# A change to a kernel

A Trainium2 kernel in raw Bass. Each change is traced through the code before it is run; then its result is given, and at the end why.

## The inputs

The reference program's inputs, by name, type and shape:

~~~text
x: float32 [4, 512, 512]
ctx_2048: float32 [4, 512, 512]
mask_BxS2_bk0: bool [4, 512]
L0_attn_in_proj_w: float32 [2320, 512]
L0_attn_out_proj_w: float32 [512, 1024]
L0_attn_D: float32 [16]
L0_attn_dt_bias: float32 [16]
L0_attn_A_log: float32 [16]
L0_attn_bnorm_w: float32 [128]
L0_attn_cnorm_w: float32 [128]
L0_attn_ln_w: float32 [512]
L0_attn_ln_b: float32 [512]
L0_ffn_W_r: float32 [512, 1]
L0_ffn_b_r: float32 [1]
L0_ffn_W1: float32 [512, 2048]
L0_ffn_b1: float32 [2048]
L0_ffn_W2: float32 [2048, 512]
L0_ffn_b2: float32 [512]
L0_ffn_position_ids: int32 [4, 1024]
L0_ffn_cache_position: int32 [1024]
L1_attn_weight_qkv: float32 [768, 512]
L1_attn_weight_proj: float32 [512, 512]
L1_ffn_w1: float32 [1408, 512]
L1_ffn_w2: float32 [512, 1408]
L1_ffn_w3: float32 [1408, 512]
~~~

## The kernel

This version passes the check below. Parts that the changes do not touch are left out, as marked.

~~~python
from contextlib import ExitStack
import numpy as np
import concourse.bass as bass
from concourse import mybir
F32 = mybir.dt.float32
F32R = mybir.dt.float32r
BF16 = mybir.dt.bfloat16
F8 = mybir.dt.float8e4
U32 = mybir.dt.uint32
U8 = mybir.dt.uint8
ALU = mybir.AluOpType
ACT = mybir.ActivationFunctionType
AX = mybir.AxisListType
SIZE = {F32: 4, F32R: 4, BF16: 2, U8: 1, F8: 1}
P = 128
BATCH, SEQ, D = 4, 512, 512
NT = BATCH * SEQ // P
TPB = SEQ // P
KD = D // P
EPS = 1e-5
DI, DS, NH, HD = 1024, 128, 16, 64
DPROJ = 2 * DI + 2 * DS + NH
# ... lines 23 to 39 left out
HANDED_ON = {"squared": ("bc_squared", NT), "d_mean": ("bc_turned", NT), "e_mean": ("bcT_ready", NT),
             "f_mean": ("pair_done", NT), "e_centred": ("cb_ready", NT), "e_back": ("xs_ready", 2 * NT), "f_centred": ("sums_done", NT),
# ... lines 42 to 48 stand in the diff
def behind(n, lags):
    return [n - lag if 0 <= n - lag < NT else None for lag in range(lags)]
class Waits:
    def __init__(self, engine, sig):
        self.engine, self.sig, self.seen = engine, sig, {}
    def wait_ge(self, name, count):
        if self.seen.get(name, 0) < count:
            self.engine.wait_ge(self.sig(name), count + HANDED_ON.get(name, (name, 0))[1])
            self.seen[name] = count
# ... lines 58 to 63 left out
class Banks:
    def __init__(self, banks, held):
        self.banks, self.held, self.now = banks, held, 0.0
        self.free = dict.fromkeys(range(len(banks)), 0.0)
        self.of, self.let_go = {}, {}
    def claim(self, w, key, name, count):
        at = min(self.free, key=self.free.get)
        if at in self.let_go:
            w.wait_ge(*self.let_go[at])
        self.let_go[at] = (name, count)
        self.of[key] = self.banks[at]
        long, after = self.held[key[0]]
        self.now += long
        self.free[at] = self.now + after
        return self.banks[at]
    def use(self, some):
        self.free = dict.fromkeys(some, self.now)
class Region:
    def __init__(self, nc, start, end):
        self.nc, self.at, self.end = nc, start, end
    def room(self, shape, dt):
        size = SIZE[dt]
        for extent in shape[1:]:
            size *= extent
        return -(-size // 32) * 32
    def one(self, name, shape, dt=F32):
        at, self.at = self.at, self.at + self.room(shape, dt)
        assert self.at <= self.end, (name, self.at, self.end)
        return self.nc.alloc_sbuf_tensor_at(name, list(shape), dt, offset=at)
    def ring(self, name, count, shape, dt=F32):
        return [self.one(f"{name}_{n}", shape, dt) for n in range(count)]
def decoder_kernel(nc, x_in, ctx_in, ctxT_in, mask_in, win_in, wout_in, d_in, dtb_in, alog_in, bw_in, cw_in,
                   lnw_in, lnb_in, wr_in, br_in, w1_in, b1_in, w2_in, b2_in, wqkv_in, wproj_in,
                   f1_in, f2_in, f3_in, out):
    with ExitStack() as top:
        signals = {}
        def sig(name):
            name = HANDED_ON.get(name, (name, 0))[0]
            if name not in signals:
                signals[name] = top.enter_context(nc.semaphore(name))
            return signals[name]
        banks = Banks([top.enter_context(nc.psum_tensor(f"bank{i}", [P, 512], F32)) for i in range(8)], {
            "un": (0.5, 4.5), "proj0": (1.5, 7), "proj_x": (2.8, 2), "proj_z": (2.8, 3), "bcT": (0.3, 2.5),
            "sums": (0.6, 2), "cum": (0.2, 2), "pair": (0.3, 2), "decay": (0.6, 2.5), "off": (0.9, 3), "y": (1.8, 3), "state": (0.9, 3),
            "yT": (0.5, 7.5), "out": (5.5, 2), "u": (0.5, 2.5), "scores": (3.5, 3), "p": (0.5, 3), "read": (2.6, 3),
            "row": (0.6, 2), "pos": (0.5, 2), "rows": (5, 3), "place": (0.5, 2), "acc": (0, 0), "up": (2.8, 2),
            "scatter": (0.9, 2), "du": (0.5, 3), "qkv": (2.1, 2), "o": (0.5, 2), "attended": (3.5, 2), "eu": (0.5, 2), "limits": (0.3, 12), "total": (0.3, 5),
# ... lines 111 to 114 left out
        ident, ones = fixed.one("ident", [P, P]), fixed.one("ones", [P, 1])
        mhalf = fixed.one("mhalf", [P, 8])
        b_sum = fixed.one("b_sum", [P, NT])
        ph = Region(nc, fixed.at, top_end)
# ... lines 119 to 152 left out
        cuts = [(2 * DI, DPROJ), (DI, DI + 512), (DI + 512, 2 * DI), (0, 512), (512, DI)]
# ... lines 154 to 171 left out
        def heads(ap, a, b):
            return ap[:, a:b].unsqueeze(2).broadcast_to([P, b - a, HD])
        def by_head(ap):
            return ap.rearrange("p (h d) -> p h d", d=HD)
        def order_of(m):
            b, c = divmod(m, TPB)
            return 3 * b + c - 1, 3 * b + c
        rt = Region(nc, fixed.at, top_end)
        gathered_hi, gathered_lo = (rt.one(n, [P, KD, BATCH * SLOTS], F32R) for n in ("gathered_hi", "gathered_lo"))
        place_start = rt.at
# ... lines 182 to 194 stand in the diff
        rt.at += KD * HID
        first_stage = Region(nc, rt.at, top_end).one("first_stage", [P, KD * HID])
# ... lines 197 to 201 left out
        chunk_place = Region(nc, chunks_start, top_end)
        wchunk = [chunk_place.ring(f"wchunk{m}", WCHUNKS, [P, D]) for m in range(2)]
        qtmp_start = chunks_start - 2 * SEQ * SIZE[F32]
        qtmp = Region(nc, qtmp_start, chunks_start).one("qtmp", [P, 2 * SEQ])
        ph = Region(nc, rt.at, qtmp_start)
# ... lines 207 to 228 stand in the diff
        c_h = ph.ring("c_h", 2, [P, BATCH * SLOTS])
        hT_hi, hT_lo = (ph.ring(n, 2, [P, BATCH * SLOTS], F32R) for n in ("hT_hi", "hT_lo"))
# ... lines 231 to 236 left out
        blk_place = Region(nc, blk_start, wqkv_start)
# ... lines 238 to 292 left out
        PRODS, PVS, ADDS = [0], [0], [0]
# ... lines 294 to 302 left out
        squared, squared_at = [0], {}
# ... lines 304 to 309 left out
        def tensor_program(e):
            w = Waits(e, sig)
            def product(bank, pairs, start=True, stop=True):
                for n, (a, b) in enumerate(pairs):
                    made = e.matmul(bank, a, b, start=start and n == 0, stop=stop and n == len(pairs) - 1)
                return made
            def thrice(a_hi, a_lo, b_hi, b_lo):
                return [(a_hi, b_hi), (a_hi, b_lo), (a_lo, b_hi)]
            def turn(bank, src, n, idn):
                for k in range(n):
                    made = e.transpose(bank[:, k * P:(k + 1) * P], src[:, k * P:(k + 1) * P], idn[:])
                return made
# ... lines 322 to 357 left out
            def pair(m):
                bank = banks.claim(w, ("pair", m), "cb_ready", m + 1)
                w.wait_ge("bcT_ready", m + 1)
                e.matmul(bank[:, 0:P], cb[:], cT[:], start=True, stop=True).then_inc(sig("pair_done"), 1)
# ... lines 362 to 397 left out
            def turn_y(k, n):
                bank = banks.claim(w, ("yT", k, n), "yT_lo", 2 * k + n + 1)
                w.wait_ge("y_gated", 2 * k + n + 1)
                turn(bank, y[k % 2][:, n * 512:(n + 1) * 512], 4, ident).then_inc(sig("y_turned"), 1)
            def mix_out(k):
                bank = banks.claim(w, ("out", k), "x_mixed", k + 1)
                w.wait_ge("win_lo", NP)
                w.wait_ge("yT_lo", 2 * k + 2)
# ... lines 406 to 411 stand in the diff
            project(0, 2)
            project(0, 3)
# ... lines 414 to 416 left out
            for i in range(1, NT + 2):
                m, k = i - 1, i - 2
                new, mix, old = i < NT, m < NT, 0 <= k
                if new:
                    project(i, 0)
                if mix:
                    turn_bc(m)
                    sums(m)
# ... lines 425 to 436 stand in the diff
                if mix:
                    decay(m, 2)
                    off_product(m, 0)
                if old:
                    turn_y(k, 1)
                if mix:
                    y_product(m, 0)
                if new:
                    project(i, 3)
                if mix:
                    decay(m, 3)
                if new:
                    running(i)
                    project(i, 4)
# ... lines 451 to 472 stand in the diff
                turn(bank, sc[i % 3], TPB, ident).then_inc(sig("p_turned"), 1)
            def recall(i):
                b = i // TPB
                bank = banks.claim(w, ("read", i), "x_recalled", i + 1)
                w.wait_ge("pT_lo", i + 1)
                for k in range(TPB):
                    w.wait_ge("ctx_lo", 2 * b + k // 2 + 1)
                    cols = slice(k * P, (k + 1) * P)
                    made = product(bank[:], thrice(pT_hi[i % 2][:, cols], pT_lo[:, cols], ctx_hi[:, k, :],
                                                   ctx_lo[b % 2][:, k, :]), start=k == 0, stop=k == TPB - 1)
                made.then_inc(sig("recalled"), 1)
            def turn_limits(n):
                b, c = divmod(n, TPB)
                if c:
                    return
                bank = banks.claim(w, ("limits", b), "scale_step", 3 * b + 1)
                w.wait_ge("consts", 2)
                w.wait_ge("limits_made", b + 1)
                e.transpose(bank[0:KD * KD, 0:P], bscale[:, b, 0, :], ident[:]).then_inc(sig("limits_turned"), 1)
            def spread_tops(n):
                b, c = divmod(n, TPB)
                if c:
                    return
                w.wait_ge("tops_made", b + 1)
                e.transpose(banks.of["limits", b][:, P:P + KD * KD], tops[0:KD * KD, b:b + 1].broadcast_to([KD * KD, P]),
                            ident[0:KD * KD, 0:KD * KD]).then_inc(sig("limits_turned"), 1)
# ... lines 499 to 508 left out
            def positions(n):
# ... lines 510 to 516 left out
                e.matmul(bank[:, 0:TPB], ones[:].broadcast_to([P, P]), route[b][:, 5, :], start=False, stop=True).then_inc(
                    sig("route_turn"), 1)
            def gather(n):
# ... lines 520 to 524 left out
                for k in range(KD):
                    made = product(bank[:, k * P:(k + 1) * P],
                                   [(u3[b % 2][:, c, k * P:(k + 1) * P], pick[:, c, :]) for c in range(TPB)])
                made.then_inc(sig("route_turn"), 1)
            def turn_pick(n):
                b, c = divmod(n, TPB)
                if c < TPB - 1:
# ... lines 532 to 538 stand in the diff
                if t2 is not None:
                    turn_p(t2)
# ... lines 541 to 547 stand in the diff
                if t2 is not None:
                    spread_tops(t2)
                if t0 is not None:
                    turn_u(t0)
# ... lines 552 to 557 left out
            def ffn_up(f):
# ... lines 559 to 566 left out
                product(bank[:], pairs).then_inc(sig("up_done"), 1)
# ... lines 568 to 671 left out
        def vector_program(e):
# ... lines 673 to 738 left out
                e.tensor_tensor(cb[:], banks.of["pair", m][:, 0:P], upto_r[:].bitcast(F32), ALU.mult).then_inc(sig("cb_ready"), 1)
# ... lines 740 to 784 left out
                e.tensor_tensor(part, part, zs[m % 2][:, cols], ALU.mult).then_inc(sig("y_gated"), 1)
# ... lines 786 to 799 left out
            def add_state(m):
                b, c = divmod(m, TPB)
                if c == TPB - 1:
                    return
                _, si = order_of(m)
                for n in range(2):
                    bank, part = banks.of["state", m, n], state[:, n * 512:(n + 1) * 512]
                    w.wait_ge("state_done", 2 * si + n + 1)
                    if c:
                        w.wait_ge("state_decayed", 2 * b + c)
                        e.tensor_tensor(part, part, bank[:], ALU.add).then_inc(sig("state_ready"), 1)
                    else:
                        if b:
                            w.wait_ge("off_done", 6 * b)
                        e.tensor_copy(part, bank[:]).then_inc(sig("state_ready"), 1)
# ... lines 815 to 819 left out
            def add_mixed(k):
                w.wait_ge("x_scaled", k + 1)
# ... lines 822 to 827 stand in the diff
            scale_un(0)
# ... lines 829 to 831 left out
            e.tensor_reduce(eye_h[:], ident[:].rearrange("p (b h) -> p h b", h=NH // 2), AX.X, ALU.add)
            e.tensor_reduce(band[:], ident[:].rearrange("p (b h) -> p b h", h=NH // 2), AX.X, ALU.add).then_inc(
                sig("mixer_consts"), 1)
            w.wait_ge("mixer_consts", 2)
            e.tensor_reduce(signs[:], band[:].rearrange("p (b s) -> p s b", s=2), AX.X, ALU.add).then_inc(
# ... lines 837 to 853 left out
            for i in range(1, NT + 2):
                m, k = i - 1, i - 2
                new, mix, old = i < NT, m < NT, 0 <= k
                if i + 1 < NT:
# ... lines 858 to 863 stand in the diff
                    dt_raw(i)
                    scale_bc(i)
                if mix:
                    mask_pair(m)
                if i + 1 < NT:
                    scale_un(i + 1)
# ... lines 870 to 875 stand in the diff
                    low_yT(k, 0)
                if mix:
# ... lines 878 to 880 left out
                if mix:
# ... lines 882 to 897 left out
                if mix:
                    scale_off(m, 1)
                if new:
                    spread_cum(i, 0)
                    spread_cum(i, 1)
                if mix:
                    gate_y(m, 1)
                    decay_state(m)
# ... lines 906 to 914 stand in the diff
                if n:
# ... lines 916 to 922 left out
                e.tensor_tensor(val, val, tmp, ALU.add).then_inc(sig("vector_step"), 1)
                w.wait_ge("vector_step", own.next())
                e.tensor_tensor(val, val, tmp, ALU.subtract).then_inc(sig(done), 1)
            def mask_scores(i):
                b, s = i // TPB, sm[i % 3]
                w.wait_ge("hidden", b + 1)
# ... lines 929 to 935 stand in the diff
                e.tensor_scalar(s[:, 2:3], s[:, 0:1], -1e29, None, ALU.is_lt).then_inc(sig("bias_ready"), 1)
            def invert_sum(i):
# ... lines 938 to 940 left out
                e.tensor_tensor(s[:, 4:5], s[:, 3:4], s[:, 2:3], ALU.add).then_inc(sig("sm_step"), 1)
# ... lines 942 to 949 left out
            def low_ctx(n, half):
# ... lines 951 to 954 left out
                w.wait_ge("ctx_hi", 2 * b + half + 1)
                e.tensor_tensor(ctx_lo[b % 2][:, rows, :], ctx[b % 2][:, rows, :], ctx_hi[:, rows, :].bitcast(F32),
                                ALU.subtract).then_inc(sig("ctx_lo"), 1)
            def add_recalled(i):
                w.wait_ge("sm_step", 2 * i + 2)
                w.wait_ge("recalled", i + 1)
                if i >= 2:
                    w.wait_ge("v_mean", i - 1)
                e.scalar_tensor_tensor(out=x[i][:], in0=banks.of["read", i][:], scalar=sm[i % 3][:, 5:6], in1=x[i][:],
                                       op0=ALU.mult, op1=ALU.add, accum_out=c_mv[i % 2][:, 0:1]).then_inc(
# ... lines 965 to 981 left out
            def select(n):
# ... lines 983 to 989 left out
                for c in range(TPB):
                    made = e.tensor_scalar(spare[:], wrow[:], wc[:, c:c + 1], None, ALU.is_ge, ALU.add,
                                           accum_out=cnt[:, c:c + 1])
# ... lines 993 to 999 left out
                for c in range(1, TPB):
                    w.wait_ge("route_step", 7 * b + 1 + c)
                    e.tensor_tensor(acc[:, c:c + 1], acc[:, c - 1:c], sel[:, c - 1:c], ALU.add).then_inc(
                        sig("route_step"), 1)
            def pick_slots(n):
# ... lines 1005 to 1013 left out
                e.tensor_scalar(pos, pos, -1.0, None, ALU.add).then_inc(sig("route_step"), 1)
# ... lines 1015 to 1021 left out
            def low_gathered(n):
                b, c = divmod(n, TPB)
                if c < TPB - 1:
                    return
                slots = slice(b * SLOTS, (b + 1) * SLOTS)
# ... lines 1027 to 1040 stand in the diff
                    return
                w.wait_ge("limits_turned", 2 * b + 1)
                e.tensor_reduce(tops[0:KD * KD, b:b + 1], banks.of["limits", b][0:KD * KD, 0:P], AX.X,
                                ALU.max).then_inc(sig("tops_made"), 1)
            def memory_scales(n):
                b, c = divmod(n, TPB)
# ... lines 1047 to 1057 left out
            def memory_magic(b, n):
                part = wq[:, b].rearrange("p k n -> p (k n)")[:, n * 2 * SEQ:(n + 1) * 2 * SEQ]
                w.wait_ge("q_step", 4 * (2 * b + n) + 1)
# ... lines 1061 to 1076 left out
                e.tensor_reduce(fs[:, 4 * n + 3:4 * n + 4], banks.of["total", n][:, 0:ABS], AX.X, ALU.add).then_inc(
                    sig("total_kept"), 1)
# ... lines 1079 to 1084 left out
            def ternary_part(n, q):
# ... lines 1086 to 1092 left out
                e.tensor_scalar(part, part, -1.0, MAGIC, ALU.max, ALU.add).then_inc(sig("vector_step"), 1)
# ... lines 1094 to 1097 left out
            for n in range(NT + 7):
                t0, t1, t2, t3, t4, t5, t6, t7 = (n - lag if 0 <= n - lag < NT else None for lag in range(8))
# ... lines 1100 to 1103 left out
                if t1 is not None:
                    mask_scores(t1)
                if t2 is not None:
                    quantise(t2, 0)
                if n == NT + 4:
                    low_half(0, 0)
                if t5 is not None:
# ... lines 1111 to 1117 stand in the diff
                if t4 is not None:
                    select(t4)
                if t7 is not None:
                    low_gathered(t7)
                if t2 is not None:
                    invert_sum(t2)
# ... lines 1124 to 1162 left out
            def add_routed(n):
# ... lines 1164 to 1167 left out
                e.scalar_tensor_tensor(out=x[i][:], in0=banks.of["scatter", n][:], scalar=route[b][:, 2, c:c + 1],
                                       in1=x[i][:], op0=ALU.mult, op1=ALU.add,
                                       accum_out=d_sum[:, n:n + 1]).then_inc(sig("x_routed"), 1)
# ... lines 1171 to 1334 left out
        def scalar_program(e):
# ... lines 1336 to 1339 left out
            def scale_x(i):
# ... lines 1341 to 1343 left out
                e.activation(x[i][:], x[i][:], ACT.Identity, bias=a_rs[b % 2][:, 4, c:c + 1],
                             scale=a_rs[b % 2][:, 3, c:c + 1]).then_inc(sig("x_scaled"), 1)
# ... lines 1346 to 1350 left out
            def square_bc(i):
# ... lines 1352 to 1357 left out
                for n in range(2):
                    made = e.activation(bc_half(i, n)[:], bank[:, n * DS:(n + 1) * DS], ACT.Square,
                                        accum_out=sq[i % 2][:, n:n + 1])
# ... lines 1361 to 1377 left out
            def tanh_z(i, n):
# ... lines 1379 to 1381 left out
                e.activation(zs[i % 2][:, n * 512:(n + 1) * 512], banks.of["proj_z", i, 3 + n][:], ACT.Tanh,
                             scale=0.5).then_inc(sig("z_tanh"), 1)
# ... lines 1384 to 1391 left out
            def high_cum(i):
                w.wait_ge("cum_done", i + 1)
                e.activation(cum[:], banks.of["cum", i][:, 0:P], ACT.Copy).then_inc(sig("cum_hi"), 1)
            def shape_cum(i):
# ... lines 1396 to 1400 left out
                for g, rows in enumerate(head_rows):
                    made = e.activation(cum_s[g][rows, :], cum[rows, :].bitcast(F32), ACT.Identity,
                                        bias=signs[rows, 0:1], scale=signs[rows, 1:2])
                made.then_inc(sig("cum_shaped"), 1)
                w.wait_ge("cum_shaped", 2 * i + 1)
                e.activation(cum[:], cum[:].bitcast(F32), ACT.Identity, bias=signs[:, 1:2],
                             scale=signs[:, 0:1]).then_inc(sig("cum_shaped"), 1)
# ... lines 1408 to 1416 left out
            def high_yT(k, n):
                w.wait_ge("y_turned", 2 * k + n + 1)
                if k:
                    w.wait_ge("out_done", k)
                else:
# ... lines 1422 to 1427 stand in the diff
            high_piece(2)
            square_bc(0)
# ... lines 1430 to 1443 left out
            for i in range(1, NT + 2):
                m, k = i - 1, i - 2
                new, mix, old = i < NT, m < NT, 0 <= k
# ... lines 1447 to 1463 left out
                if new:
                    keep_xs(i, 0)
                    keep_xs(i, 1)
                if old:
                    high_yT(k, 0)
                if mix:
# ... lines 1470 to 1504 stand in the diff
                if c == 0 and b >= 2:
# ... lines 1506 to 1516 stand in the diff
                e.activation(sc[i % 3][:], sc[i % 3][:], ACT.Exp, bias=s[:, 1:2], scale=SCALE,
                             accum_out=s[:, 3:4]).then_inc(sig("exped"), 1)
            def keep_pT(i):
# ... lines 1520 to 1522 left out
                e.activation(pT_hi[i % 2][:], banks.of["p", i][:], ACT.Copy).then_inc(sig("pT_ready"), 1)
            def keep_row(n):
# ... lines 1525 to 1530 left out
                e.activation(wrow[:], banks.of["row", b][:], ACT.Copy).then_inc(sig("route_kept"), 1)
            def high_gathered(n):
# ... lines 1533 to 1536 left out
                e.activation(gathered_hi[:, :, b * SLOTS:(b + 1) * SLOTS],
                             banks.of["rows", b][:].rearrange("p (k s) -> p k s", k=KD), ACT.Copy).then_inc(
# ... lines 1539 to 1545 left out
            def high_half(m, f):
# ... lines 1547 to 1551 left out
                e.activation(half_hi[m][f % 2][:], wchunk[m][f % WCHUNKS][:], ACT.Copy).then_inc(
                    sig(f"half_hi_{m}"), 1)
            def sum_abs(n, part):
# ... lines 1555 to 1561 left out
                e.activation((absd if n else first_absd)[:], stages[n][:, cols], ACT.Abs,
                             accum_out=abs_sum[:, part:part + 1]).then_inc(sig("abs_summed"), 1)
            def high_ctx(n, half):
# ... lines 1565 to 1571 left out
                e.activation(ctx_hi[:, rows, :], ctx[b % 2][:, rows, :], ACT.Copy).then_inc(sig("ctx_hi"), 1)
# ... lines 1573 to 1575 left out
            w.wait_ge("x_mixed", NT)
            for n in range(NT + 7):
# ... lines 1578 to 1592 stand in the diff
                if n == NT + 4:
# ... lines 1594 to 1619 left out
            def keep_x(i):
                b, c = divmod(i, TPB)
                w.wait_ge("kept_ready", 4 * b + 4)
                e.activation(x[i][:], x[i][:], ACT.Identity, bias=route[b][:, 0, c:c + 1],
                             scale=route[b][:, 1, c:c + 1]).then_inc(sig("x_kept"), 1)
# ... lines 1625 to 1782 left out
        def gpsimd_program(e):
# ... lines 1784 to 1861 left out
            def hide_columns():
# ... lines 1863 to 1867 left out
                for q in range(NG):
                    rows = far_rows[q // 2]
                    e.tensor_copy(cum_h[q][rows], off[rows, P:2 * P].unsqueeze(1).broadcast_to([3, HG, P])).then_inc(
                        sig("far_rows"), 1)
                    w.wait_ge("far_rows", 14 + q)
            def skip_y(m):
                w.wait_ge("xs_ready", 2 * m + 2)
                if m >= 2:
                    w.wait_ge("y_turned", 2 * (m - 2) + 2)
# ... lines 1877 to 1880 left out
            def add_off(m, n):
# ... lines 1882 to 1887 left out
                e.tensor_tensor(y[m % 2][:, cols], y[m % 2][:, cols], off[:], ALU.add).then_inc(sig("y_off"), 1)
            def weigh_xs(m):
# ... lines 1890 to 1892 left out
                w.wait_ge("ex_ready", m + 1)
# ... lines 1894 to 1899 stand in the diff
            diagonal(upto[:], 1.0, ALU.is_ge, 1, -1, 0.0, "consts", 4)
# ... lines 1901 to 1908 left out
            for i in range(1, NT + 2):
                m = i - 1
                new, mix = i < NT, m < NT
                if new:
                    root_bc(i)
                if mix and i > 1:
                    skip_y(m)
                if new:
                    decay_logs(i)
                if i == 1:
# ... lines 1919 to 1953 stand in the diff
                    return
                shift, scale, sel, acc = (route[b][:, k, :] for k in (0, 1, 4, 5))
                w.wait_ge("picked", b + 1)
                w.wait_ge("route_turn", 4 * b + 2)
                w.wait_ge("v_ready", TPB * b + TPB)
                e.tensor_scalar(acc, sel, -1.0, 1.0, ALU.mult, ALU.add).then_inc(sig("kept_ready"), 1)
                w.wait_ge("kept_ready", 4 * b + 1)
                e.tensor_tensor(scale, scale, acc, ALU.mult).then_inc(sig("kept_ready"), 1)
# ... lines 1962 to 1976 stand in the diff
                    .unsqueeze(2).broadcast_to([P, 2 * KD, P])
            def scale_up(b, n):
                view, scale = by_block(b, n, 2)
                w.wait_ge("scale_step", 3 * b + 3)
                w.wait_ge("scored", TPB * b + TPB)
                e.tensor_tensor(view, view, scale, ALU.mult).then_inc(sig("q_step"), 1)
            def half_memory(b, n):
                return wq[:, b].rearrange("p k n -> p (k n)")[:, n * 2 * SEQ:(n + 1) * 2 * SEQ]
            def round_add(b, n):
                w.wait_ge("fp8_magic", 2 * b + n + 1)
                e.tensor_tensor(half_memory(b, n), half_memory(b, n), qtmp[:], ALU.add).then_inc(sig("q_step"), 1)
            def round_off(b, n):
                w.wait_ge("q_step", 4 * (2 * b + n) + 2)
                e.tensor_tensor(half_memory(b, n), half_memory(b, n), qtmp[:], ALU.subtract).then_inc(
                    sig("q_step"), 1)
            def scale_down(b, n):
                view, scale = by_block(b, n, 3)
                w.wait_ge("q_step", 4 * (2 * b + n) + 3)
                e.tensor_tensor(view, view, scale, ALU.mult).then_inc(sig("q_step"), 1)
# ... lines 1996 to 1999 left out
            w.wait_ge("x_mixed", NT)
# ... lines 2001 to 2003 left out
            for n in range(NT + 7):
                t0, t1, t2, t3, t4, t5, t6, t7 = (n - lag if 0 <= n - lag < NT else None for lag in range(8))
                if t6 is not None:
# ... lines 2007 to 2025 stand in the diff
                if t7 is not None:
# ... lines 2027 to 2050 left out
            def attend_part(n, t):
                if t > n % BATCH:
                    return
                turn = PVS[n] + t - 1
# ... lines 2055 to 2069 left out
            def minus_mean(n, k):
                name, mv = "def"[k], d_mv[k][n % 2]
# ... lines 2072 to 2078 left out
            def deviation(n, k):
                name, mv, at = "def"[k], d_mv[k][n % 2], (3, 2, 2)[k] * n
# ... lines 2081 to 2110 left out
            for n in range(NT + 15):
                t0, t1, t2, t3, t4, t5, t6, t7, t8, t9, t10, t11, t12, t13, t14, t15 = behind(n, 16)
# ... lines 2113 to 2142 left out
        def sync_program(e):
# ... lines 2144 to 2151 left out
            def load_memory(b):
                if b < in_win:
                    w.wait_ge("projected", len(cuts) * NT)
# ... lines 2155 to 2165 stand in the diff
            def load_chunk(f):
                for m, src in enumerate((w1_in, w2_in)):
# ... lines 2168 to 2187 left out
            for dst, src in ((dtb, dtb_in), (nega, alog_in), (dvec, d_in)):
                e.dma_start(dst[:], src.broadcast_to([P, NH])).then_inc(sig("small_loaded"), 16)
# ... lines 2190 to 2234 left out
            for n in range(NT + 15):
                t0, t1, t2, t3, t4, t5, t6, t7, t8, t9, t10, t11, t12, t13, t14, t15 = behind(n, 16)
# ... lines 2237 to 2295 left out
~~~

## The check

Each version is built for the chip and then run in the instruction-level simulator with its race detector on. The run must end, and the outputs must be finite and agree with the reference within bounds. A version can fail by a data race, a semaphore race, a deadlock, NaN or inf, wrong values, a read of memory that it has not written, or a refusal by the build. The simulator fills memory that was never written with NaN and refuses most reads of bytes that still belong to an earlier tile.

## Change 1, to the kernel above

~~~diff
--- before.py
+++ after.py
@@ -42,7 +42,7 @@
              "f_scale": ("ex_ready", NT), "f_rounded": ("y_skip", NT), "h_scale": ("x_scaled", NT),
              "oT_lo": ("z_ready", 2 * NT), "wproj_hi": ("yT_hi", 2 * NT), "wproj_lo": ("yT_lo", 2 * NT),
              "h_rounded": ("out_done", NT), "h_gain": ("bc_scaled", NT), "v_ready": ("y_done", 2 * NT),
-             "q_step": ("y_gated", 2 * NT), "u_mean": ("y_turned", 2 * NT), "v_mean": ("y_added", 2 * NT),
+             "q_step": ("y_gated", 2 * NT), "u_mean": ("cum_shaped", 2 * NT), "v_mean": ("y_added", 2 * NT),
              "tops_made": ("z_tanh", 2 * NT), "limits_made": ("dt_log", 3 * NT), "limits_turned": ("bc_rms", 2 * NT),
              "scale_step": ("cum_done", NT), "weighed": ("cum_hi", NT), "picked": ("cum_lo", NT),
              "pT_lo": ("decay_exp", 4 * NT), "ctx_hi": ("decay_summed", 4 * NT), "ctx_lo": ("w_ready", 4 * NT)}
@@ -182,13 +182,17 @@
         place = rt.ring("place", BATCH, [P, SEQ])
         route = rt.ring("route", BATCH, [P, 8, TPB])
         place_end = rt.at
+        early = Region(nc, place_start, place_end)
+        mk_first, hide_first = early.one("mk_first", [P, SEQ], U8), early.one("hide_first", [P, SEQ], BF16)
         b1, b2 = rt.one("b1", [P, KF]), rt.one("b2", [P, D])
         spare_end = rt.at
         in_win = (win_end - rt.at) // (KD * SEQ * SIZE[F32])
         wq = rt.one("wq", [P, BATCH, KD, SEQ])
         bscale = rt.one("bscale", [P, BATCH, 4, KD * KD])
         read_place = Region(nc, rt.at, rt.at + 2 * KD * HID)
-        ctx_hi = read_place.one("ctx_hi", [P, TPB, D], F32R)
+        b_u, b_uT = read_place.ring("b_u", 2, [P, D]), read_place.ring("b_uT", 2, [P, D])
+        b_mv = read_place.ring("b_mv", 2, [P, 8])
+        b_squares = read_place.one("b_squares", [P, D], BF16)
         first_absd = read_place.one("first_absd", [P, KD * HID // ABS], BF16)
         f1 = rt.one("f1", [P, KD, HID], F8)
         f1_end = rt.at
@@ -207,22 +211,21 @@
         ctx_start = ph.at
         ctx = ph.ring("ctx", 2, [P, TPB, D])
         ctx_lo = Region(nc, ctx_start, ph.at).ring("ctx_lo", 2, [P, TPB, D], F32R)
+        ctx_hi = ph.one("ctx_hi", [P, TPB, D], F32R)
         mk = ph.ring("mk", 2, [P, SEQ], U8)
         hide = ph.ring("hide", 2, [P, SEQ], BF16)
         wr, br = ph.one("wr", [P, D]), ph.one("br", [P, 1])
         before = ph.one("before", [P, P])
         count = ph.one("count", [P, SLOTS])
         tops = ph.one("tops", [P, BATCH])
-        b_mv = ph.ring("b_mv", 2, [P, 8])
         c_mv = ph.ring("c_mv", 2, [P, 8])
-        b_squares = ph.one("b_squares", [P, D], BF16)
-        b_u, b_uT = ph.ring("b_u", 2, [P, D]), ph.ring("b_uT", 2, [P, D])
         sc = ph.ring("sc", 3, [P, SEQ])
         pT_hi, pT_lo = ph.ring("pT_hi", 2, [P, SEQ], F32R), ph.one("pT_lo", [P, SEQ], F32R)
         sm = ph.ring("sm", 3, [P, 6])
         u3 = ph.ring("u3", 2, [P, TPB, D])
         wrow, spare = ph.one("wrow", [P, SEQ]), ph.one("spare", [P, SEQ])
         pick = ph.one("pick", [P, TPB, SLOTS])
+        masks, hidden = [mk_first, mk[1], mk[0], mk[1]], [hide_first, hide[1], hide[0], hide[1]]
         ph = Region(nc, rt.at, qtmp_start)
         blk_start = ph.at
         half_hi, half_lo = ([ph.ring(f"{n}{m}", 2, [P, D], F32R) for m in range(2)] for n in ("half_hi", "half_lo"))
@@ -406,6 +409,18 @@
                 product(bank[:], [pair for c in range(DI // P) for pair in thrice(
                     yT_hi[:, c * P:(c + 1) * P], yT_lo[:, c * P:(c + 1) * P], wout_hi[:, c, :],
                     wout_lo[:, c, :])]).then_inc(sig("out_done"), 1)
+            def turn_u(i):
+                bank = banks.claim(w, ("u", i), "uT_hi", NT + i + 1)
+                w.wait_ge("u_ready", NT + i + 1)
+                turn(bank, b_u[i % 2], KD, ident).then_inc(sig("u_turned"), 1)
+            def scores(i):
+                b = i // TPB
+                bank = banks.claim(w, ("scores", i), "masked", i + 1)
+                w.wait_ge("uT_hi", NT + i + 1)
+                w.wait_ge(f"ctxT_loaded_{b}", 16)
+                uT = b_uT[i % 2]
+                product(bank[:], [(uT[:, k * P:(k + 1) * P], wq[:, b, k, :]) for k in range(KD)]).then_inc(
+                    sig("scored"), 1)
             turn_un(0)
             project(0, 0)
             project(0, 1)
@@ -425,12 +440,14 @@
                     decay(m, 0)
                 if i + 1 < NT:
                     turn_un(i + 1)
-                if mix:
+                if mix and new:
                     pair(m)
                 if old:
                     turn_y(k, 0)
                 if mix:
                     decay(m, 1)
+                if mix and not new:
+                    pair(m)
                 if new:
                     project(i, 1)
                     project(i, 2)
@@ -451,22 +468,16 @@
                 if mix:
                     off_product(m, 1)
                     y_product(m, 1)
+                if i == NT + 1:
+                    scores(0)
+                    turn_u(2)
                 if old:
                     mix_out(k)
+                if i == NT:
+                    turn_u(0)
+                    turn_u(1)
                 if mix:
                     state_product(m)
-            def turn_u(i):
-                bank = banks.claim(w, ("u", i), "uT_hi", NT + i + 1)
-                w.wait_ge("u_ready", NT + i + 1)
-                turn(bank, b_u[i % 2], KD, ident).then_inc(sig("u_turned"), 1)
-            def scores(i):
-                b = i // TPB
-                bank = banks.claim(w, ("scores", i), "masked", i + 1)
-                w.wait_ge("uT_hi", NT + i + 1)
-                w.wait_ge(f"ctxT_loaded_{b}", 16)
-                uT = b_uT[i % 2]
-                product(bank[:], [(uT[:, k * P:(k + 1) * P], wq[:, b, k, :]) for k in range(KD)]).then_inc(
-                    sig("scored"), 1)
             def turn_p(i):
                 bank = banks.claim(w, ("p", i), "pT_lo", i + 1)
                 w.wait_ge("exped", i + 1)
@@ -532,7 +543,12 @@
                     return
                 bank = banks.claim(w, ("place", b), "route_kept", 3 * b + 3)
                 turn(bank, pick[:].rearrange("p c s -> p (c s)"), TPB, ident).then_inc(sig("route_turn"), 1)
-            for n in range(NT + 7):
+            scores(1)
+            turn_p(0)
+            turn_limits(0)
+            scores(2)
+            spread_tops(0)
+            for n in range(3, NT + 7):
                 t0, t1, t2, t3, t4, t5, t6, t7 = (n - lag if 0 <= n - lag < NT else None for lag in range(8))
                 if t3 is not None:
                     recall(t3)
@@ -541,7 +557,7 @@
                     turn_limits(t2)
                 if t7 is not None:
                     turn_pick(t7)
-                if t1 is not None:
+                if t1 is not None and t1 > 2:
                     scores(t1)
                 if t4 is not None:
                     spread_weights(t4)
@@ -822,6 +838,14 @@
                 w.wait_ge("out_done", k + 1)
                 e.scalar_tensor_tensor(out=x[k][:], in0=banks.of["out", k][:], scalar=0.5, in1=x[k][:],
                                        op0=ALU.mult, op1=ALU.add, accum_out=b_sum[:, k:k + 1]).then_inc(sig("x_mixed"), 1)
+            def memory_limits(n):
+                b, c = divmod(n, TPB)
+                if c:
+                    return
+                flat = wq[:, b].rearrange("p k n -> p (k n)")
+                w.wait_ge(f"ctxT_loaded_{b}", 16)
+                e.tensor_reduce(bscale[:, b, 0, :], flat.rearrange("p (g n) -> p g n", n=P), AX.X, ALU.max,
+                                apply_absolute_value=True).then_inc(sig("limits_made"), 1)
             a_stats(0)
             normal(0)
             low_piece(0)
@@ -858,6 +882,8 @@
                     normal(i + 1)
                 if mix:
                     turned_bc(m)
+                if i == NT:
+                    add_state(m - 1)
                 if i == 1:
                     gate_z(0, 1)
                 if new:
@@ -870,6 +896,8 @@
                 if mix:
                     weigh_pair(m, 0)
                     weigh_pair(m, 1)
+                if i == NT:
+                    add_mixed(k - 1)
                 if i == 1:
                     low_piece(5)
                 if old:
@@ -906,9 +934,11 @@
                 if new:
                     spread_cum(i, 2)
                     spread_cum(i, 3)
-                if old:
+                if i == NT + 1:
+                    memory_limits(0)
+                if old and i != NT - 1:
                     add_mixed(k)
-                if mix:
+                if mix and i != NT - 1:
                     add_state(m)
             dotted = []
             def to_fp8(val, tmp, done, n):
@@ -929,7 +959,7 @@
                 if i >= 3:
                     w.wait_ge("p_turned", i - 2)
                 w.wait_ge("scored", i + 1)
-                e.tensor_tensor_reduce(sc[i % 3][:], banks.of["scores", i][:], hide[b % 2][:], 1.0, -3e38, ALU.add,
+                e.tensor_tensor_reduce(sc[i % 3][:], banks.of["scores", i][:], hidden[b][:], 1.0, -3e38, ALU.add,
                                        ALU.max, s[:, 0:1]).then_inc(sig("masked"), 1)
                 w.wait_ge("masked", i + 1)
                 e.tensor_scalar(s[:, 1:2], s[:, 0:1], -1e29, -SCALE, ALU.max, ALU.mult)
@@ -1027,14 +1057,6 @@
                 w.wait_ge("route_kept", 3 * b + 2)
                 e.tensor_tensor(gathered_lo[:, :, slots], banks.of["rows", b][:].rearrange("p (k s) -> p k s", k=KD),
                                 gathered_hi[:, :, slots].bitcast(F32), ALU.subtract).then_inc(sig("gathered_lo"), 1)
-            def memory_limits(n):
-                b, c = divmod(n, TPB)
-                if c:
-                    return
-                flat = wq[:, b].rearrange("p k n -> p (k n)")
-                w.wait_ge(f"ctxT_loaded_{b}", 16)
-                e.tensor_reduce(bscale[:, b, 0, :], flat.rearrange("p (g n) -> p g n", n=P), AX.X, ALU.max,
-                                apply_absolute_value=True).then_inc(sig("limits_made"), 1)
             def memory_tops(n):
                 b, c = divmod(n, TPB)
                 if c:
@@ -1111,7 +1133,7 @@
                     pick_slots(t5)
                 if t2 is not None:
                     memory_scales(t2)
-                if t0 is not None:
+                if t0 is not None and t0 > 0:
                     memory_limits(t0)
                 if n == NT + 4:
                     low_half(0, 1)
@@ -1422,6 +1444,31 @@
                     w.wait_ge("win_lo", NP)
                 e.activation(yT_hi[:, n * 512:(n + 1) * 512], banks.of["yT", k, n][:], ACT.Copy).then_inc(
                     sig("yT_hi"), 1)
+            def square_rows(i, name, mv):
+                w.wait_ge(f"{name}_mean", i + 1)
+                if i >= 2:
+                    w.wait_ge(f"{name}_rstd", 3 * (i - 2) + 1)
+                w.wait_ge("squared", squared[0])
+                e.activation(b_squares[:], x[i][:], ACT.Square, bias=mv[:, 1:2], accum_out=mv[:, 2:3]).then_inc(
+                    sig("squared"), 1)
+                squared[0] += 1
+                squared_at[name, i] = squared[0]
+            def square_u(i):
+                square_rows(i, "u", b_mv[i % 2])
+            def square_v(i):
+                square_rows(i, "v", c_mv[i % 2])
+            def normal_u(i):
+                mv = b_mv[i % 2]
+                w.wait_ge("u_rstd", 3 * i + 3)
+                if i >= 2:
+                    w.wait_ge("u_turned", NT + i - 1)
+                e.activation(b_u[i % 2][:], x[i][:], ACT.Identity, bias=mv[:, 4:5], scale=mv[:, 3:4]).then_inc(
+                    sig("u_ready"), 1)
+            def keep_uT(i):
+                w.wait_ge("u_turned", NT + i + 1)
+                if i >= 2:
+                    w.wait_ge("scored", i - 1)
+                e.activation(b_uT[i % 2][:], banks.of["u", i][:], ACT.Copy).then_inc(sig("uT_hi"), 1)
             high_piece(0)
             high_uT(0)
             high_piece(1)
@@ -1470,35 +1517,28 @@
                     exp_decay(m, 2)
                 if new:
                     tanh_z(i, 0)
+                if i == NT:
+                    square_u(0)
+                    square_u(1)
+                if i == NT + 1:
+                    keep_uT(0)
                 if mix:
                     exp_decay(m, 3)
                 if new:
                     high_cum(i)
                 if old:
                     high_yT(k, 1)
+                if i == NT:
+                    normal_u(0)
+                    normal_u(1)
+                    square_u(2)
+                if i == NT + 1:
+                    keep_uT(1)
+                    normal_u(2)
+                    keep_uT(2)
                 if new:
                     shape_cum(i)
                     tanh_z(i, 1)
-            def square_rows(i, name, mv):
-                w.wait_ge(f"{name}_mean", i + 1)
-                if i >= 2:
-                    w.wait_ge(f"{name}_rstd", 3 * (i - 2) + 1)
-                w.wait_ge("squared", squared[0])
-                e.activation(b_squares[:], x[i][:], ACT.Square, bias=mv[:, 1:2], accum_out=mv[:, 2:3]).then_inc(
-                    sig("squared"), 1)
-                squared[0] += 1
-                squared_at[name, i] = squared[0]
-            def square_u(i):
-                square_rows(i, "u", b_mv[i % 2])
-            def square_v(i):
-                square_rows(i, "v", c_mv[i % 2])
-            def normal_u(i):
-                mv = b_mv[i % 2]
-                w.wait_ge("u_rstd", 3 * i + 3)
-                if i >= 2:
-                    w.wait_ge("u_turned", NT + i - 1)
-                e.activation(b_u[i % 2][:], x[i][:], ACT.Identity, bias=mv[:, 4:5], scale=mv[:, 3:4]).then_inc(
-                    sig("u_ready"), 1)
             def normal_v(i):
                 b, c = divmod(i, TPB)
                 w.wait_ge("v_rstd", 3 * i + 3)
@@ -1506,11 +1546,6 @@
                     w.wait_ge("route_turn", 4 * b - 5)
                 e.activation(u3[b % 2][:, c, :], x[i][:], ACT.Identity, bias=route[b][:, 0, c:c + 1],
                              scale=route[b][:, 1, c:c + 1]).then_inc(sig("v_ready"), 1)
-            def keep_uT(i):
-                w.wait_ge("u_turned", NT + i + 1)
-                if i >= 2:
-                    w.wait_ge("scored", i - 1)
-                e.activation(b_uT[i % 2][:], banks.of["u", i][:], ACT.Copy).then_inc(sig("uT_hi"), 1)
             def exp_scores(i):
                 s = sm[i % 3]
                 w.wait_ge("bias_ready", i + 1)
@@ -1578,15 +1613,15 @@
                 t0, t1, t2, t3, t4, t5, t6, t7 = (n - lag if 0 <= n - lag < NT else None for lag in range(8))
                 if t3 is not None:
                     high_ctx(t3, 1)
-                if t0 is not None:
+                if t0 is not None and t0 > 2:
                     square_u(t0)
-                if t1 is not None:
+                if t1 is not None and t1 > 2:
                     normal_u(t1)
                 if t4 is not None:
                     square_v(t4)
                 if t5 is not None:
                     keep_row(t5)
-                if t1 is not None:
+                if t1 is not None and t1 > 2:
                     keep_uT(t1)
                 if t2 is not None:
                     exp_scores(t2)
@@ -1894,6 +1929,39 @@
                 w.wait_ge("y_done", 2 * m + 2)
                 e.tensor_tensor(by_head(xs[m % 2][:]), by_head(xs[m % 2][:]), heads(ex[m % 2][:, 1, :], 0, NH),
                                 ALU.mult).then_inc(sig("xs_weighted"), 1)
+            def row_mean(i, name, summed, total, mv):
+                w.wait_ge(summed, i + 1)
+                if i >= 2:
+                    w.wait_ge(f"{name}_rstd", 3 * i - 3)
+                e.tensor_scalar(mv[:, 1:2], total, -1.0, 1.0 / D, ALU.mult, ALU.mult).then_inc(sig(f"{name}_mean"), 1)
+            def row_deviation(i, name, mv, scale, shift, read):
+                w.wait_ge("squared", squared_at[name, i])
+                if i >= 2:
+                    w.wait_ge(read, i - 1 + (NT if name == "u" else 0))
+                e.tensor_scalar(scale, mv[:, 2:3], 1.0 / D, EPS, ALU.mult, ALU.add).then_inc(sig(f"{name}_rstd"), 1)
+                w.wait_ge(f"{name}_rstd", 3 * i + 1)
+                e.tensor_tensor(scale, scale, mhalf[:, 0:1], ALU.pow).then_inc(sig(f"{name}_rstd"), 1)
+                w.wait_ge(f"{name}_rstd", 3 * i + 2)
+                e.tensor_scalar(shift, mv[:, 1:2], scale, 1.0, ALU.mult, ALU.mult).then_inc(sig(f"{name}_rstd"), 1)
+            def mean_u(i):
+                row_mean(i, "u", "x_mixed", b_sum[:, i:i + 1], b_mv[i % 2])
+            def mean_v(i):
+                row_mean(i, "v", "x_recalled", c_mv[i % 2][:, 0:1], c_mv[i % 2])
+            def deviation_u(i):
+                mv = b_mv[i % 2]
+                row_deviation(i, "u", mv, mv[:, 3:4], mv[:, 4:5], "u_ready")
+            def deviation_v(i):
+                b, c = divmod(i, TPB)
+                row_deviation(i, "v", c_mv[i % 2], route[b][:, 1, c:c + 1], route[b][:, 0, c:c + 1], "v_ready")
+            def hide_masked(n):
+                b, c = divmod(n, TPB)
+                if c:
+                    return
+                w.wait_ge(f"mask_loaded_{b % 2}", 16 * (b // 2 + 1))
+                if b >= 2:
+                    w.wait_ge("masked", TPB * (b - 1))
+                e.tensor_scalar(hidden[b][:], masks[b][:], -1.0, 1e30, ALU.add, ALU.mult).then_inc(
+                    sig("hidden"), 1)
             diagonal(ident[:], 0.0, ALU.not_equal, -1, 1, 1.0, "consts", 0)
             e.memset(ones[:], 1.0).then_inc(sig("consts"), 1)
             e.memset(mhalf[:], -0.5).then_inc(sig("consts"), 1)
@@ -1919,35 +1987,24 @@
                     skip_y(m)
                 if i + 2 < NT and (i + 2) % TPB == 0:
                     stats((i + 2) // TPB + 1)
+                if i == NT:
+                    w.wait_ge("projected", len(cuts) * NT)
+                    w.wait_ge("cum_shaped", 2 * NT)
+                    mean_u(0)
+                    mean_u(1)
+                    hide_masked(0)
                 if mix:
                     add_off(m, 0)
+                if i == NT:
+                    deviation_u(0)
+                    deviation_u(1)
+                    mean_u(2)
+                if mix:
                     add_off(m, 1)
+                if i == NT:
+                    deviation_u(2)
                 if mix:
                     weigh_xs(m)
-            def row_mean(i, name, summed, total, mv):
-                w.wait_ge(summed, i + 1)
-                if i >= 2:
-                    w.wait_ge(f"{name}_rstd", 3 * i - 3)
-                e.tensor_scalar(mv[:, 1:2], total, -1.0, 1.0 / D, ALU.mult, ALU.mult).then_inc(sig(f"{name}_mean"), 1)
-            def row_deviation(i, name, mv, scale, shift, read):
-                w.wait_ge("squared", squared_at[name, i])
-                if i >= 2:
-                    w.wait_ge(read, i - 1 + (NT if name == "u" else 0))
-                e.tensor_scalar(scale, mv[:, 2:3], 1.0 / D, EPS, ALU.mult, ALU.add).then_inc(sig(f"{name}_rstd"), 1)
-                w.wait_ge(f"{name}_rstd", 3 * i + 1)
-                e.tensor_tensor(scale, scale, mhalf[:, 0:1], ALU.pow).then_inc(sig(f"{name}_rstd"), 1)
-                w.wait_ge(f"{name}_rstd", 3 * i + 2)
-                e.tensor_scalar(shift, mv[:, 1:2], scale, 1.0, ALU.mult, ALU.mult).then_inc(sig(f"{name}_rstd"), 1)
-            def mean_u(i):
-                row_mean(i, "u", "x_mixed", b_sum[:, i:i + 1], b_mv[i % 2])
-            def mean_v(i):
-                row_mean(i, "v", "x_recalled", c_mv[i % 2][:, 0:1], c_mv[i % 2])
-            def deviation_u(i):
-                mv = b_mv[i % 2]
-                row_deviation(i, "u", mv, mv[:, 3:4], mv[:, 4:5], "u_ready")
-            def deviation_v(i):
-                b, c = divmod(i, TPB)
-                row_deviation(i, "v", c_mv[i % 2], route[b][:, 1, c:c + 1], route[b][:, 0, c:c + 1], "v_ready")
             def keep_factors(n):
                 b, c = divmod(n, TPB)
                 if c < TPB - 1:
@@ -1962,15 +2019,6 @@
                 e.tensor_tensor(shift, shift, acc, ALU.mult).then_inc(sig("kept_ready"), 1)
                 w.wait_ge("kept_ready", 4 * b + 3)
                 e.tensor_scalar(scale, scale, 1.0, 1.0, ALU.add, ALU.mult).then_inc(sig("kept_ready"), 1)
-            def hide_masked(n):
-                b, c = divmod(n, TPB)
-                if c:
-                    return
-                w.wait_ge(f"mask_loaded_{b % 2}", 16 * (b // 2 + 1))
-                if b >= 2:
-                    w.wait_ge("masked", TPB * (b - 1))
-                e.tensor_scalar(hide[b % 2][:], mk[b % 2][:], -1.0, 1e30, ALU.add, ALU.mult).then_inc(
-                    sig("hidden"), 1)
             def by_block(b, n, scale):
                 part = wq[:, b].rearrange("p k n -> p (k n)")[:, n * 2 * SEQ:(n + 1) * 2 * SEQ]
                 return part.rearrange("p (g n) -> p g n", n=P), bscale[:, b, scale, n * 2 * KD:(n + 1) * 2 * KD] \
@@ -2007,19 +2055,19 @@
                     quantise(scale_down, t6, 0)
                 if t7 is not None:
                     quantise(round_add, t7, 1)
-                if t2 is not None:
+                if t2 is not None and t2 > 0:
                     hide_masked(t2)
                 if t6 is not None:
                     quantise(scale_up, t6, 1)
                 if t7 is not None:
                     quantise(round_off, t7, 1)
-                if t0 is not None:
+                if t0 is not None and t0 > 2:
                     mean_u(t0)
                 if t5 is not None:
                     quantise(round_add, t5, 0)
                     mean_v(t5)
                     quantise(round_off, t5, 0)
-                if t1 is not None:
+                if t1 is not None and t1 > 2:
                     deviation_u(t1)
                 if t5 is not None:
                     deviation_v(t5)
@@ -2155,11 +2203,13 @@
                 else:
                     w.wait_ge("x_mixed", NT)
                 e.dma_start(wq[:, b], ctxT_in[b]).then_inc(sig(f"ctxT_loaded_{b}"), 16)
-                w.wait_ge("x_mixed", NT)
+                if b:
+                    w.wait_ge("x_mixed", NT)
                 if b >= 2:
                     w.wait_ge("hidden", b - 1)
-                e.dma_start(mk[b % 2][:], mask_in[b:b + 1, :].broadcast_to([P, SEQ])).then_inc(
+                e.dma_start(masks[b][:], mask_in[b:b + 1, :].broadcast_to([P, SEQ])).then_inc(
                     sig(f"mask_loaded_{b % 2}"), 16)
+                w.wait_ge("x_mixed", NT)
                 if b >= 2:
                     w.wait_ge("recalled", TPB * (b - 1))
                 e.dma_start(ctx[b % 2][:], ctx_in[b]).then_inc(sig(f"ctx_loaded_{b % 2}"), 16)
~~~

### Trace

1. Hunks in order.
- `HANDED_ON`: `u_mean` moves from `y_turned` to `cum_shaped`, base 2*NT = 32.
- Layout: `mk_first`/`hide_first` over `place`; `b_u`, `b_uT`, `b_mv`, `b_squares` in `read_place`; `ctx_hi` to `ph`; lists `masks`, `hidden`.
- Tensor queue: `turn_u`, `scores` hoisted; at i=16 `pair` follows `decay(m, 1)`; `turn_u(0..2)` and `scores(0)` enter the mixer loop; the next loop starts at 3 after a hand-written prologue.
- Vector queue: `memory_limits` hoisted; at i=15 `add_mixed(k)` and `add_state(m)` are skipped and run at i=16 as `add_state(m - 1)` and `add_mixed(k - 1)`; `mask_scores` reads `hidden[b]`.
- Scalar queue: `square_u`, `normal_u`, `keep_uT` for 0..2 in i=16 and 17.
- GpSimd queue: means, deviations and `hide_masked(0)` in i=16, after two waits.
- Sync queue: the mask 0 load loses its `x_mixed` wait.

2. Does the new alias mix increments? `shape_cum` gives two `cum_shaped` increments for each i, 32 in all. GpSimd waits `w.wait_ge("cum_shaped", 2 * NT)` before `mean_u(0)`, so the next increment makes 33, and `square_u(0)` waits 32+1. A wait at or below 32 is met only by the scalar queue. Closed by that wait.

3. Space. `ph` loses 4096+4096+64+1024 = 9280 bytes per partition and gains `ctx_hi`, 4*512*4 = 8192, so it shrinks by 1088. `read_place` goes from 8192 to 9280 before `first_absd`; HID and ABS stand in left-out lines, so that total cannot be formed. `mk_first` 512 plus `hide_first` 1024 fit in `place[0]`, 2048.

4. Who writes the masks? `masks[0]` is `mk_first`, loaded by sync and read by `hide_masked(0)` after `mask_loaded_0` reaches 16; `hidden[0]` is written there before the `hidden` wait of `mask_scores`. Batch 2 uses `mk[0]`/`hide[0]` for the first time. Batch 3 reuses `mk[1]`: its load waits `hidden` 2, and its write of `hide[1]` waits `masked` 8. These close. What the mixer keeps under `place` and `read_place` is in left-out lines; the printed waits are `projected` 80 and, through `u_mean`, the same for the scalar queue.

5. Scalar and GpSimd cycle at i=16? `mean_u(0)`, `mean_u(1)` need `x_mixed` 1 and 2, long past. `deviation_u(0)` needs `square_u(0)`, which needs `u_mean` 1. `mean_u(2)` needs `u_rstd` 3, given by `deviation_u(0)`; `square_u(2)` follows `normal_u(1)`; `deviation_u(2)` needs `u_ready` 17, from `normal_u(0)`. No cycle among these.

6. The delayed vector work. Before, at i=15, `add_mixed(13)` ended the iteration; now it stands at i=16 after `mask_pair(15)`, `weigh_pair(15, 0)` and `weigh_pair(15, 1)`. `mix_out(13)` still claims its bank at i=15 with `banks.claim(w, ("out", k), "x_mixed", k + 1)`, released only at `x_mixed` 14. Does the tensor queue need that bank before the vector queue reaches `add_mixed(13)`?

7. Bank allocation is static: `at = min(self.free, key=self.free.get)`. Let T be `now` just before `mix_out(13)`. `out` has (5.5, 2): now T+5.5, free at T+7.5. `state_product(14)` has c=2, and `add_state` reads `banks.of["state", m, n]` for n = 0, 1, so two claims of (0.9, 3) follow: free T+9.4, then T+10.3, now T+7.3. The three take distinct banks, because other banks have smaller free times. At T, before these three claims, the last `y` is free at T+3; `yT` for (13, 1) is free 7.5 after its claim, and y 1.8, proj_z 2.8, decay 0.6, cum 0.2, proj_z 2.8, off 0.9, y 1.8 = 10.9 have elapsed since. The remaining five are therefore all free by T+3.

8. Claims at i=16, where `new` is false and no `turn_un` runs. `turn_bc(15)` as `bcT` (0.3, 2.5): old bank, free T+10.1. `sums(15)` (0.6, 2): old bank, T+10.2. `decay(15, 0)` (0.6, 2.5): old bank, T+11.3. `turn_y(14, 0)` (0.5, 7.5): old bank, T+16.8. `decay(15, 1)`: old bank, T+12.4. The five old banks are spent. The sixth claim is the moved `pair(15)`. The candidates are out at 7.5, state 9.4 and 10.3, bcT 10.1, sums 10.2, the rest later. The minimum is the bank of `out` 13.

9. So `pair(15)` runs `w.wait_ge(*self.let_go[at])` with ("x_mixed", 14) before its matmul. `x_mixed` 14 comes only from `add_mixed(13)`. On the vector queue that call sits behind `mask_pair(15)`, which reads `banks.of["pair", m]` and so must wait for `pair_done` 16, an increment on the matmul that is blocked. The Trainium skill's PSUM page states that the vector queue is strict FIFO, so `add_mixed(13)` cannot overtake. Tensor waits on vector and vector waits on tensor.

10. Could the count be off by one? The bodies of `turn_bc`, `sums` and `decay` are left out. The `held` table has separate keys `bcT`, `sums` and `decay`. `decay` is called for n = 0..3 beside four `exp_decay`, and each covers NH/4 heads of 128 columns, 512 fp32, the skill's full 2 KiB bank. One claim per call is the natural reading. With one claim fewer, the out bank would fall to `decay(15, 2)`, which `add_mixed(13)` does not follow, and the cycle would vanish. Nothing printed points to a missing claim. In the old order the vector queue had issued `add_mixed(13)` before any i=16 work, so the same collision only stalled briefly.

11. The delayed `add_state(14)` comes right after `turned_bc(15)`, before `mask_pair`. Its inputs come from i=15, and `off_product(15, 0)` consumes the state later in i=16, so its place closes. The prologue `scores(1)`, `turn_p(0)`, `turn_limits(0)`, `scores(2)`, `spread_tops(0)` replaces trips 0..2; `memory_limits(0)` at i=17 precedes `turn_limits(0)`.

12. Forecast: the circular wait between `pair(15)` and `add_mixed(13)` does not depend on timing, since bank choice is fixed at build. It comes before the later reuse of `read_place`, whose deciding lines are left out. The run should stop at i=16 with the tensor queue on `x_mixed` 14 and the vector queue on `pair_done` 16. The remaining doubt is the unseen claim bodies.

Verdict before the run: it deadlocks (chance of passing: 29 in 100).

### Result

The version deadlocked.

~~~text
DeadlockException: Deadlock detected!
simulate(): machine quiescent with 18 timeline(s) still parked — deadlock:
  core 0 I-11817: parked on SemWait { wait: SyncWait { sync_type: semaphore, id: 135, ant_name: Some("off_scaled"), wait_mode: sem_ge_imm, wait_value: Some(23), wait_reg: None }, receive_overhead_ns: 35 }
  core 0 I-12822: parked on SemWait { wait: SyncWait { sync_type: semaphore, id: 137, ant_name: Some("x_mixed"), wait_mode: sem_ge_imm, wait_value: Some(16), wait_reg: None }, receive_overhead_ns: 0 }
  core 0 I-2790: parked on SemWait { wait: SyncWait { sync_type: semaphore, id: 137, ant_name: Some("x_mixed"), wait_mode: sem_ge_imm, wait_value: Some(14), wait_reg: None }, receive_overhead_ns: 12 }
  core 0 I-6884: parked on SemWait { wait: SyncWait { sync_type: semaphore, id: 121, ant_name: Some("pair_done"), wait_mode: sem_ge_imm, wait_value: Some(16), wait_reg: None }, receive_overhead_ns: 7 }
[cut]
~~~

## Trying a fix

Steps 8 and 9 found it: I-2790, on `x_mixed` 14, is the claim of `pair(15)`; I-6884, on `pair_done` 16, is `mask_pair(15)` ahead of `add_mixed(13)`. Steps 8 and 9 put `mask_pair(15)` ahead of `add_mixed(13)`, so the repair issues `add_mixed(13)` first; restoring only `pair` would leave `decay(15, 1)` claiming that bank. The message is cut.

~~~diff
--- before.py
+++ after.py
@@ -885,4 +885,5 @@
                 if i == NT:
                     add_state(m - 1)
+                    add_mixed(k - 1)
                 if i == 1:
                     gate_z(0, 1)
@@ -897,6 +898,4 @@
                     weigh_pair(m, 0)
                     weigh_pair(m, 1)
-                if i == NT:
-                    add_mixed(k - 1)
                 if i == 1:
                     low_piece(5)
~~~

`add_mixed(13)` needs `out_done` 14, from `mix_out(13)` at i=15, and `x_scaled` 14. Neither follows `pair(15)`, so `x_mixed` 14 arrives and the bank is released. The order 13, 14, 15 and every count stay, as does the static bank choice. The remaining risk is a fault that the deadlock hid: the early buffers in `read_place` and `place` may cover mixer data whose last uses are in left-out lines. That keeps the chance moderate. Chance of passing: 66 in 100.

The patched version passed the check.

The run confirms that issuing `add_mixed(13)` before `mask_pair(15)` ends the deadlock, and that no second fault shows; the patched version was not run on a chip. That I-2790 is the claim of `pair(15)`, and that `decay(15, 1)` would otherwise draw the bank, rest on left-out claim bodies. The patch cures the fault. It gives up only the part of the delay that put `add_mixed(13)` behind `mask_pair(15)` and both `weigh_pair` calls.

## Why change 1 failed

`banks.claim` picks banks at build time, so an operation that releases a bank must not stand behind work that needs a later claim of that bank. Before the change `add_mixed(13)` was issued at i = 15, ahead of all vector work of i = 16. The waits are the kernel's own semaphore waits in FIFO queues, so a chip would hang as well (not run).

The trace in hindsight. The forecast was right; steps 8 and 9 decided it. Step 6 says that `add_mixed(13)` ended the iteration at i=15; in the old order `add_state(14)` came after it and ended the iteration. Two further remarks are loose. Step 10 speaks of "the same collision" in the old order; there `pair(15)` stood before `turn_y(14, 0)`, so by the trace's own count the sixth claim, and with it that bank, fell to `decay(15, 1)`. Step 12 puts the stop before the reuse of `read_place`; `mean_u(0)` and `mean_u(1)` write `b_mv` there on the GpSimd queue without waiting for `pair(15)`, so that part of the reuse need not come later. None of the three touches the forecast. Steps 7, 8 and 10 rested on left-out claim bodies, one claim per call; the results settle that a claim no later than `pair(15)` meets the bank, and leave open which one. Step 3's `read_place` total and step 4's mixer tenants stay uncounted, though the patched version passed with the same layout.

To carry over. When a bank-releasing operation is moved later on an in-order queue, replay the static bank choice and check that no operation now ahead of it waits for work that its own queue issues at or behind a claim that needs that release.
